# A change to a kernel

A Trainium2 kernel in raw Bass. Each change is traced through the code before it is run; then its result is given, and at the end why.

## The inputs

From the reference program:

~~~python
kernel_name = 'mk_perceiver_d1_seqx_r4_bc1ea7'
~~~

The reference program's inputs, by name, type and shape:

~~~text
x: float32 [32, 64, 256]
ctx_768: float32 [32, 1601, 192]
L0_xattn_w_q: float32 [256, 1024]
L0_xattn_w_kv: float32 [192, 2048]
L0_xattn_w_out: float32 [1024, 256]
L0_xattn_b_out: float32 [256]
L0_attn_time_decay: float32 [256]
L0_attn_time_first: float32 [256]
L0_attn_time_mix_key: float32 [1, 1, 256]
L0_attn_time_mix_value: float32 [1, 1, 256]
L0_attn_time_mix_receptance: float32 [1, 1, 256]
L0_attn_Wk: float32 [256, 256]
L0_attn_Wv: float32 [256, 256]
L0_attn_Wr: float32 [256, 256]
L0_attn_Wo: float32 [256, 256]
L0_attn_bo: float32 [256]
L0_ffn_w1: float32 [256, 1024]
L0_ffn_b1: float32 [1024]
L0_ffn_w2: float32 [1024, 256]
L0_ffn_b2: float32 [256]
~~~

## The kernel

This version passes the check below. Parts that the changes do not touch are left out, as marked.

~~~python
import numpy as np
import concourse.bass as bass
from concourse import mybir
from contextlib import ExitStack
F32 = mybir.dt.float32
F32R = mybir.dt.float32r
ALU = mybir.AluOpType
ACT = mybir.ActivationFunctionType
AX = mybir.AxisListType
P = 128
NB, NQ, DM = 32, 64, 256
NKV, DC = 1601, 192
NH, DH = 16, 64
INNER = NH * DH
HQ = NH * NQ
TOK = NB * NQ
TT = TOK // P
DCB = DC - P
SCALE = DH ** -0.5
EPS = 1e-5
def bits(ap):
    return ap.bitcast(F32)
# ... lines 23 to 27 left out
def project_queries(nc, x, w_q, wkT, qk_dram):
    KB = DM // P
    NC, CT = 4, TOK // 4
    CB = CT // NQ
    HP = NH // 2
    NSTG = 4
    PPB = HP // NSTG
    with ExitStack() as ctx:
        sb = lambda name, shape, dt=F32: ctx.enter_context(nc.sbuf_tensor("p1_" + name, shape, dt))
        pb = lambda name, shape: ctx.enter_context(nc.psum_tensor("p1_" + name, shape, F32))
        sem = lambda name: ctx.enter_context(nc.semaphore("p1_" + name))
# ... lines 39 to 54 left out
        x_in, wq_in, wk_in = sem("x_in"), sem("wq_in"), sem("wk_in")
# ... lines 56 to 61 left out
        stored = [sem(f"stored{i}") for i in range(NSTG)]
# ... lines 63 to 66 left out
        def _(sp):
            sp.dma_start(xt[:, :, :], x.rearrange("(t b) q d -> (b q) t d", b=P // NQ)).then_inc(x_in, 16)
# ... lines 69 to 71 left out
            with sp.Fori(0, NC) as c:
                for i in range(NSTG):
# ... lines 74 to 76 left out
                    for buf, rows in zip(staged[i], (slice(0, P), slice(P, DC))):
                        dst = qk_dram[bass.ds(c * CB, CB), rows, cols].rearrange("b c n -> c b n")
                        sp.dma_start(dst, buf[:, :, :, :].rearrange("p b h q -> p b (h q)")).then_inc(stored[i], 16)
# ... lines 80 to 82 left out
        def _(pool):
            identity(nc, pool, ident, ident_done)
            pool.wait_ge(wq_hi_done, 1)
            nc.gpsimd.tensor_tensor(wq_lo[:, :, :], wq[:, :, :], bits(wq_hi[:, :, :]), ALU.subtract).then_inc(wq_lo_done, 1)
            pool.wait_ge(wk_hi_done, 1)
            nc.gpsimd.tensor_tensor(wks_lo[:, :, :], wks[:, :, :], bits(wks_hi[:, :, :]), ALU.subtract).then_inc(wk_lo_done, 1)
        def evacuate(eng, scalar, c, j, first):
            i, jj = divmod(j, PPB)
            buf_a, buf_b = staged[i]
            for r in range(2):
                eng.wait_ge(qk_ready, c * NH + (2 * j + r + 1))
                if not first and jj == 0 and r == 0:
                    eng.wait_ge(stored[i], c * 32)
# ... lines 96 to 98 left out
                if scalar:
                    nc.scalar.activation(dst, src, ACT.Copy).then_inc(evac_act, 1)
# ... lines 101 to 103 left out
        def _(act):
            act.wait_ge(wq_in, 16)
            nc.scalar.activation(wq_hi[:, :, :], wq[:, :, :], ACT.Copy).then_inc(wq_hi_done, 1)
            act.wait_ge(stat_done, TT + TT + 1)
            nc.scalar.activation(std[:, 1, :], std[:, 0, :], ACT.Sqrt).then_inc(std_done, 1)
            act.wait_ge(wk_in, 32)
            nc.scalar.activation(wks_hi[:, :, :], wks[:, :, :], ACT.Copy).then_inc(wk_hi_done, 1)
            def x_hi(n):
                c, k = divmod(n, KB)
                act.wait_ge(tp_ready, n + 1)
                nc.scalar.activation(xT_hi[:, k, c * CT:(c + 1) * CT], tp[n % 2][:, :], ACT.Copy).then_inc(tp_hi, 1)
            def chunk(c, first):
                for j in range(HP):
                    act.wait_ge(q_ready, c * HP + (j + 1))
                    if not first or j >= 2:
                        act.wait_ge(qk_ready, c * NH + 2 * (j - 1))
                    s = stack[:, j % 2]
                    nc.scalar.activation(s[0:DH, 0, :], qp[j % 2][0:DH, :], ACT.Copy, scale=SCALE)
                    nc.scalar.activation(s[DH:P, 1, :], qp[j % 2][DH:P, :], ACT.Copy, scale=SCALE).then_inc(stack_hi, 1)
                    if j >= 1:
                        evacuate(act, True, c, j - 1, first)
                    elif not first:
                        evacuate(act, True, c - 1, HP - 1, False)
                    if first and j + AHEAD < NT:
                        x_hi(j + AHEAD)
# ... lines 129 to 135 left out
        def _(dve):
            dve.wait_ge(x_in, 16)
# ... lines 138 to 142 left out
            dve.wait_ge(stat_done, 2 * TT)
            nc.vector.tensor_scalar(std[:, 0, :], mv[:, :, 1], EPS, None, ALU.add).then_inc(stat_done, 1)
            dve.wait_ge(std_done, 1)
            newton_rstd(nc, dve, std, std_done)
            for t in range(TT):
                nc.vector.tensor_scalar(xt[:, t, :], xt[:, t, :], mv[:, t, 0:1], std[:, 3, t:t + 1],
                                        ALU.subtract, ALU.mult).then_inc(xn_done, 1)
            def x_lo(n):
# ... lines 151 to 153 left out
                nc.vector.tensor_tensor(xT_lo[:, k, cols], tp[n % 2][:, :], bits(xT_hi[:, k, cols]), ALU.subtract).then_inc(tp_lo, 1)
            def chunk(c, first):
                for j in range(HP):
                    dve.wait_ge(stack_hi, c * HP + (j + 1))
                    s, q = stack[:, j % 2], qp[j % 2]
                    nc.vector.scalar_tensor_tensor(s[DH:P, 0, :], q[0:DH, :], SCALE, bits(s[0:DH, 0, :]), ALU.mult, ALU.subtract)
                    nc.vector.scalar_tensor_tensor(s[0:DH, 1, :], q[DH:P, :], SCALE, bits(s[DH:P, 1, :]), ALU.mult,
                                                   ALU.subtract).then_inc(stack_lo, 1)
                    if j >= 1:
                        evacuate(dve, False, c, j - 1, first)
                    elif not first:
                        evacuate(dve, False, c - 1, HP - 1, False)
                    if first and j + AHEAD < NT:
                        x_lo(j + AHEAD)
# ... lines 168 to 174 left out
        def _(pe):
# ... lines 176 to 186 left out
            def q_pair(c, j, first):
# ... lines 188 to 194 left out
                terms = [(wh, xh, k) for k in range(KB) for wh, xh in ((wq_hi, xT_hi), (wq_lo, xT_hi), (wq_hi, xT_lo))]
# ... lines 196 to 214 left out
            def chunk(c, first, last):
                for j in range(HP):
                    if first and j + AHEAD < NT:
                        transposes(j + AHEAD)
                    if j + 1 < HP:
                        q_pair(c, j + 1, first)
                    elif not last:
                        q_pair(c + 1, 0, False)
                    qk_pair(c, j, first)
# ... lines 224 to 226 left out
            chunk(0, True, False)
            with pe.Fori(1, NC - 1) as c:
                chunk(c, False, False)
            chunk(NC - 1, False, True)
def newton_rstd(nc, dve, std, std_done):
    nc.vector.reciprocal(std[:, 2, :], std[:, 1, :]).then_inc(std_done, 1)
    dve.wait_ge(std_done, 2)
    nc.vector.tensor_tensor(std[:, 2, :], std[:, 2, :], std[:, 0, :], ALU.mult).then_inc(std_done, 1)
    dve.wait_ge(std_done, 3)
    nc.vector.tensor_tensor(std[:, 1, :], std[:, 1, :], std[:, 2, :], ALU.add).then_inc(std_done, 1)
# ... lines 237 to 239 left out
    nc.vector.tensor_scalar(std[:, 3, :], std[:, 2, :], 2.0, None, ALU.mult).then_inc(std_done, 1)
    dve.wait_ge(std_done, 6)
def attend(nc, ctx_in, ctxT_in, qk_dram, o_dram):
    G, R = 4, 32
    KT = -(-NKV // P)
    GK = KT * R
    PW = G * GK
    LG = (NKV - (G - 1) * GK) // R
    SB = HQ // P
    STEPS = SB * NB
    SPB = 2
    SPP = SPB * SB
    PPB = SB // 2
    LAG = 4
    OB = DC // R
    CW = NKV + NKV % 2
    C = 400
    CHUNKS = [(0, C), (C, 2 * C), (2 * C, 3 * C), (3 * C, CW)]
    CHALF = [(0, 2 * C), (2 * C, CW)]
    MID = 2 * C
    PLACE = [512 - C, 512, 3 * 512 - C, 3 * 512]
    UPPER, LOWER = slice(0, DCB), slice(DCB, P)
    ROWS_B = [(UPPER, LOWER), (LOWER, UPPER)]
    THALF = [(0, 6), (6, KT)]
    MOVES = 16 * G * G
    with ExitStack() as ctx:
        sb = lambda name, shape, dt=F32: ctx.enter_context(nc.sbuf_tensor("p2_" + name, shape, dt))
        pb = lambda name, shape: ctx.enter_context(nc.psum_tensor("p2_" + name, shape, F32))
        sem = lambda name: ctx.enter_context(nc.semaphore("p2_" + name))
        raw = sb("raw", [P, KT, DC])
        stage = sb("stage", [P, 2, HQ])
        nat = [sb(f"nat{i}", [P, KT, 2 * DC], F32R) for i in range(2)]
        ct_hi = [sb(f"ct_hi{i}", [P, 2, CW], F32R) for i in range(2)]
        ct_lo = [sb(f"ct_lo{i}", [P, CW], F32R) for i in range(2)]
        q_hi = [sb(f"q_hi{i}", [P, 2, HQ], F32R) for i in range(2)]
        q_lo = [sb(f"q_lo{i}", [P, 2, HQ], F32R) for i in range(2)]
        prob = sb("prob", [P, PW])
# ... lines 277 to 288 stand in the diff
        ct_a_hi_done, ct_a_done = sem("ct_a_hi_done"), sem("ct_a_done")
        ct_b_hi_done, ct_b_done = sem("ct_b_hi_done"), sem("ct_b_done")
        q_hi_done, q_done = sem("q_hi_done"), sem("q_done")
        nat_hi_done, nat_done = sem("nat_hi_done"), sem("nat_done")
        left_ready, scores_ready = sem("left_ready"), sem("scores_ready")
        halfmax_done, max_done = sem("halfmax_done"), sem("max_done")
        exp_left, exp_done = sem("exp_left"), sem("exp_done")
        rowtot_done, rinv_done = sem("rowtot_done"), sem("rinv_done")
# ... lines 297 to 303 stand in the diff
        first_q = turned[:, 1:3, :].rearrange("p s n -> p (s n)")[:, 0:2 * HQ].rearrange("p (k n) -> p k n", n=HQ)
        first_b = turned[:, 3, 0:CW]
        by_step = lambda t: t.rearrange("p (i s x) -> p s i x", s=SB, x=R)
        stepped = lambda t: t.rearrange("p (s i x) -> p s i x", i=G, x=R)
        by_tile = lambda slot, t0, t1: landed[:, slot, :, t0:t1, :].rearrange("p i t x -> p t i x")
        def passes(eng, body):
            body(0, True, False)
            with eng.Fori(1, NB // SPB - 1) as r:
                body(r, False, False)
            body(NB // SPB - 1, False, True)
        @block.sync
        def _(sp):
            def load_raw(n):
                src = ctx_in[bass.ds(n, 1), :, :].rearrange("a k c -> (a k) c")
                for g in reversed(range(G)):
                    tiles = KT if g < G - 1 else LG
                    rows = src[g * GK:g * GK + tiles * R, :].rearrange("(t x) c -> x t c", x=R)
                    sp.dma_start(raw[g * R:(g + 1) * R, 0:tiles, :], rows).then_inc(raw_in, 16)
                tail = (G - 1) * GK + LG * R
                sp.dma_start(raw[(G - 1) * R:(G - 1) * R + NKV - tail, LG, :], src[tail:NKV, :]).then_inc(raw_in, 16)
            def load_ct_a(n, h, dst):
                lo, hi = CHALF[h]
                hi = min(hi, NKV)
                src = ctxT_in[bass.ds(n, 1), :, lo:hi].rearrange("a c k -> (a c) k")
                sp.dma_start(dst[:, 0:hi - lo], src[0:P, :]).then_inc(ct_a_in[h], 16)
            def load_ct_b(n, h, dst):
                lo, hi = CHALF[h]
                hi = min(hi, NKV)
                src = ctxT_in[bass.ds(n, 1), :, lo:hi].rearrange("a c k -> (a c) k")
                sp.dma_start(dst[0:DCB, 0:hi - lo], src[P:DC, :]).then_inc(ct_b_in[h], 16)
                sp.dma_start(dst[DCB:P, 0:hi - lo], src[P:DC, :]).then_inc(ct_b_in[h], 16)
            def load_qk(n, h, dst):
# ... lines 336 to 338 left out
                else:
                    sp.dma_start(dst[0:DCB], src[P:DC, :]).then_inc(qk_in[1], 16)
                    sp.dma_start(dst[DCB:P], src[P:DC, :]).then_inc(qk_in[1], 16)
            def move(m, par, fresh):
                sp.wait_ge(turned_done, m * 2 + 2)
                if not fresh:
                    sp.wait_ge(pt_lo_done, m * 4 - 4)
                slots = slice(2 * par, 2 * par + 2)
                for i in range(G):
                    for g in range(G):
                        dst = landed[g * R:(g + 1) * R, slots, i, :, :].rearrange("p s t x -> p s (t x)")
                        sp.dma_start(dst, turned[i * R:(i + 1) * R, slots, g * GK:(g + 1) * GK]).then_inc(moved[par], 16)
            def store(b, half):
                sp.wait_ge(o_done, b * SB + (half + 1) * (SB // 2))
                w = SB // 2
                dst = o_dram[bass.ds(b, 1), :, :].rearrange("a (k x) (i n) -> i x (a k) n", x=R, i=G)
                for i in range(G):
                    src = o_t[i * R:(i + 1) * R, :, half * w:(half + 1) * w, :].rearrange("p k s x -> p k (s x)")
                    sp.dma_start(dst[i, :, :, half * w * R:(half + 1) * w * R], src).then_inc(stored[half], 16)
            def body(r, first, last):
                for u in range(SPB):
# ... lines 360 to 403 left out
            store(NB - 1, 0)
            store(NB - 1, 1)
            for s in stored:
                sp.wait_ge(s, 16 * G * NB)
        @block.gpsimd
        def _(pool):
# ... lines 410 to 414 left out
            nc.gpsimd.memset(raw[(G - 1) * R:P, :, :], 0.0).then_inc(padded, 1)
            pool.wait_ge(padded, 5)
            def low(p, slot):
                for h, (t0, t1) in enumerate(THALF):
                    pool.wait_ge(pt_hi_done, p * 2 + (h + 1))
                    nc.gpsimd.tensor_tensor(pt_lo[:, t0:t1, :, :], by_tile(slot, t0, t1), bits(pt_hi[:, t0:t1, :, :]),
                                            ALU.subtract).then_inc(pt_lo_done, 1)
            def prepare(n, u, par, ends):
                if u in (0, 1) and not ends:
                    lo, hi = CHALF[u]
                    pool.wait_ge(ct_a_hi_done, n * 2 + (3 + u))
                    nc.gpsimd.tensor_tensor(ct_lo[1 - par][:, lo:hi], stage[:, u, 0:hi - lo], bits(ct_hi[1 - par][:, 0, lo:hi]),
                                            ALU.subtract).then_inc(ct_a_done, 1)
                if u in (3, 4) and not ends:
                    pool.wait_ge(q_hi_done, n * 2 + u)
                    nc.gpsimd.tensor_tensor(stepped(q_lo[1 - par][:, u - 3, :]), by_step(stage[:, u - 3, :]),
                                            bits(stepped(q_hi[1 - par][:, u - 3, :])), ALU.subtract).then_inc(q_done, 1)
                if u in (6, 7) and not ends:
                    lo, hi = CHALF[u - 6]
                    pool.wait_ge(ct_b_hi_done, n * 2 + (u - 3))
                    pool.wait_ge(pt_lo_done, (n * SB + u - LAG) * 2 + 2)
                    for c in (2 * (u - 6), 2 * (u - 6) + 1):
                        (c0, c1), rows = CHUNKS[c], ROWS_B[c % 2][1]
                        dst = ct_hi[1 - par][rows, 1, c0:c1]
                        nc.gpsimd.tensor_tensor(dst, stage[rows, u - 6, c0 - lo:c1 - lo], bits(dst), ALU.subtract).then_inc(ct_b_done, 1)
                    pool.wait_ge(ct_b_done, n * 4 + (2 * u - 6))
            def prepare_nat(n, h, par):
# ... lines 442 to 444 left out
                nc.gpsimd.tensor_tensor(x[:, t0:t1, DC:2 * DC], raw[:, t0:t1, :], bits(x[:, t0:t1, 0:DC]),
                                        ALU.subtract).then_inc(nat_done, 1)
            def body(r, first, last):
                for j in range(SPP):
                    u, n, par = j % SB, r * SPB + j // SB, j // SB
                    begins, ends = first and j < SB, last and j >= SB
                    if not (first and j < LAG):
                        low(r * SPP + (j - LAG), j % 4)
                    prepare(n, u, par, ends)
                    if u == 2 and not begins:
                        prepare_nat(n, 1, par)
                    if u == 5 and not ends:
                        prepare_nat(n + 1, 0, 1 - par)
            passes(pool, body)
            for j in range(LAG):
# ... lines 460 to 471 stand in the diff
                    act.wait_ge(acc_ready, p)
                for t0, t1 in THALF:
                    nc.scalar.activation(pt_hi[:, t0:t1, :, :], by_tile(slot, t0, t1), ACT.Copy).then_inc(pt_hi_done, 1)
            def prepare(n, u, par, ends):
                if u in (0, 1) and not ends:
                    lo, hi = CHALF[u]
                    act.wait_ge(ct_a_in[u], n * 16 + 32)
                    nc.scalar.activation(ct_hi[1 - par][:, 0, lo:hi], stage[:, u, 0:hi - lo], ACT.Copy).then_inc(ct_a_hi_done, 1)
                if u in (3, 4) and not ends:
                    act.wait_ge(qk_in[u - 3], (n * 16 + 32) * (u - 2))
                    nc.scalar.activation(stepped(q_hi[1 - par][:, u - 3, :]), by_step(stage[:, u - 3, :]), ACT.Copy).then_inc(q_hi_done, 1)
                if u in (6, 7) and not ends:
                    lo, hi = CHALF[u - 6]
                    act.wait_ge(ct_b_in[u - 6], n * 32 + 64)
                    nc.scalar.activation(ct_hi[1 - par][:, 1, lo:hi], stage[:, u - 6, 0:hi - lo], ACT.Copy).then_inc(ct_b_hi_done, 1)
            def prepare_nat(n, h, par, fresh):
                t0, t1 = THALF[h]
                act.wait_ge(raw_in, n * 80 + 80)
                if not fresh:
                    act.wait_ge(acc_ready, n * SB - SB)
                nc.scalar.activation(nat[par][:, t0:t1, 0:DC], raw[:, t0:t1, :], ACT.Copy).then_inc(nat_hi_done, 1)
            def step(r, j, first):
                s, par = r * SPP + j, j % 2
                act.wait_ge(max_done, s + 1)
                if not (first and j == 0):
                    act.wait_ge(turned_done, s)
                for h, (lo, hi, at, done) in enumerate(((0, MID, PLACE[0], exp_left), (MID, NKV, PLACE[2], exp_done))):
                    nc.scalar.activation(prob[:, lo:hi], scores[:, at:at + hi - lo], ACT.Exp, bias=negmax[:, par:par + 1],
# ... lines 500 to 506 stand in the diff
                    high(p, (r * (SPP // 4) + j // 4) * MOVES, j % 4, first and j == LAG)
            def body(r, first, last):
                for j in range(SPP):
                    u, n, par = j % SB, r * SPB + j // SB, j // SB
                    begins, ends = first and j < SB, last and j >= SB
                    raise_high(r, j, first)
                    drain(r, j, first)
                    prepare(n, u, par, ends)
                    if u == 2 and not begins:
                        prepare_nat(n, 1, par, first and j < 2 * SB)
                    if u == 5 and not ends:
                        prepare_nat(n + 1, 0, 1 - par, begins)
                    step(r, j, first)
            for h in range(2):
                act.wait_ge(ct_a_in[h], 16)
            nc.scalar.activation(ct_hi[0][:, 0, :], first_a, ACT.Copy).then_inc(ct_a_hi_done, 2)
            for k in range(2):
                act.wait_ge(qk_in[k], 16 * (k + 1))
                nc.scalar.activation(stepped(q_hi[0][:, k, :]), by_step(first_q[:, k, :]), ACT.Copy).then_inc(q_hi_done, 1)
            for h in range(2):
                act.wait_ge(ct_b_in[h], 32)
            nc.scalar.activation(ct_hi[0][:, 1, :], first_b, ACT.Copy).then_inc(ct_b_hi_done, 2)
            act.wait_ge(raw_in, 80)
            nc.scalar.activation(nat[0][:, :, 0:DC], raw[:, :, :], ACT.Copy).then_inc(nat_hi_done, 2)
            act.wait_ge(padded, 5)
            passes(act, body)
            for j in range(LAG + 1):
                drain(NB // SPB, j, False)
                if j < LAG:
# ... lines 536 to 560 stand in the diff
                nc.vector.tensor_reduce(halfmax[:, par, 1:2], scores[:, PLACE[2]:PLACE[2] + NKV - MID], AX.X, ALU.max,
# ... lines 562 to 568 stand in the diff
                nc.vector.transpose(turned[:, j % 4, :], prob[:, :]).then_inc(turned_done, 1)
                nc.vector.tensor_reduce(rowtot[:, par:par + 1], rowsum[:, par, :], AX.X, ALU.add).then_inc(rowtot_done, 1)
                dve.wait_ge(rowtot_done, s + 1)
                nc.vector.reciprocal(rinv[:, j % SB:j % SB + 1], rowtot[:, par:par + 1]).then_inc(rinv_done, 1)
            def body(r, first, last):
                for j in range(SPP):
                    step(r, j, first)
            dve.wait_ge(ct_a_hi_done, 2)
            nc.vector.tensor_tensor(ct_lo[0][:, :], first_a, bits(ct_hi[0][:, 0, :]), ALU.subtract).then_inc(ct_a_done, 2)
            for k in range(2):
                dve.wait_ge(q_hi_done, k + 1)
                nc.vector.tensor_tensor(stepped(q_lo[0][:, k, :]), by_step(first_q[:, k, :]), bits(stepped(q_hi[0][:, k, :])),
                                        ALU.subtract).then_inc(q_done, 1)
            dve.wait_ge(ct_b_hi_done, 2)
            for c, (c0, c1) in enumerate(CHUNKS):
                dst = ct_hi[0][ROWS_B[c % 2][1], 1, c0:c1]
                nc.vector.tensor_tensor(dst, first_b[ROWS_B[c % 2][1], c0:c1], bits(dst), ALU.subtract).then_inc(ct_b_done, 1)
            dve.wait_ge(nat_hi_done, 2)
# ... lines 587 to 593 stand in the diff
                s, b, par = r * SPP + j, r * SPB + j // SB, j // SB
                if j % SB == 0:
# ... lines 596 to 615 stand in the diff
                p, b, x = r * SPP + k, r * SPB + k // SB, nat[k // SB % 2]
                if not (first and k < 2):
                    pe.wait_ge(acc_read, p - 1)
                for h, (t0, t1) in enumerate(THALF):
                    if k % SB == 0:
# ... lines 621 to 630 stand in the diff
                    step_scores(r, j, first)
                    if not (first and j < LAG):
                        product(r, j, first)
            passes(pe, body)
            for j in range(LAG):
                product(NB // SPB, j, False)
def attention_output(nc, w_kv, w_out, b_out, x, o_dram, resid):
    NC, CT = 4, TOK // 4
    CB, CTT = CT // NQ, CT // P
    HP = NH // 2
    DEEP = 4
    W = 2 * NQ
    with ExitStack() as ctx:
        sb = lambda name, shape, dt=F32: ctx.enter_context(nc.sbuf_tensor("p3_" + name, shape, dt))
        pb = lambda name, shape: ctx.enter_context(nc.psum_tensor("p3_" + name, shape, F32))
        sem = lambda name: ctx.enter_context(nc.semaphore("p3_" + name))
# ... lines 647 to 650 left out
        bias = sb("bias", [P, DM])
        oa = [sb(f"oa{i}", [P, CB, W]) for i in range(DEEP)]
        ob = [sb(f"ob{i}", [DCB, CB, W]) for i in range(DEEP)]
        oa_hi = [sb(f"oa_hi{i}", [P, CB, W], F32R) for i in range(DEEP)]
        oa_lo = [sb(f"oa_lo{i}", [P, CB, W], F32R) for i in range(DEEP)]
        ob_both = [sb(f"ob_both{i}", [P, CB, W], F32R) for i in range(DEEP)]
        at_hi, at_lo = sb("at_hi", [P, HP, CT], F32R), sb("at_lo", [P, HP, CT], F32R)
        vp = [pb(f"vp{i}", [P, CT]) for i in range(2)]
        yp = [pb(f"yp{i}", [P, 512]) for i in range(2)]
        w_in, wo_in, x_in, b_in = sem("w_in"), sem("wo_in"), sem("x_in"), sem("b_in")
        o_in = [sem(f"o_in{i}") for i in range(DEEP)]
        zeroed, lo_zeroed, w_hi_done, w_lo_done, biased = sem("zeroed"), sem("lo_zeroed"), sem("w_hi"), sem("w_lo"), sem("biased")
        oa_hi_done, ob_hi_done, oa_lo_done, ob_lo_done = sem("oa_hi"), sem("ob_hi"), sem("oa_lo"), sem("ob_lo")
# ... lines 664 to 666 left out
        def over_chunks(eng, chunk):
            chunk(0, True, False)
            with eng.Fori(1, NC - 1) as c:
                chunk(c, False, False)
            chunk(NC - 1, False, True)
        def split_next(c, j, last, split):
            if j + DEEP < HP:
                split(c, j + DEEP)
            elif not last:
                split(c + 1, j + DEEP - HP)
        @block.sync
        def _(sp):
            sp.dma_start(wv[:, 0, :], w_kv[0:P, INNER:2 * INNER]).then_inc(w_in, 16)
            for half in (slice(0, DCB), slice(DCB, P)):
                sp.dma_start(wv[half, 1, :], w_kv[P:DC, INNER:2 * INNER]).then_inc(w_in, 16)
            def load(c, j, fresh):
                if not fresh:
                    sp.wait_ge(oa_lo_done, c * HP + (j - DEEP + 1))
                    sp.wait_ge(ob_lo_done, c * HP + (j - DEEP + 1))
                src = o_dram[bass.ds(c * CB, CB), :, j * W:(j + 1) * W]
                for dst, rows in ((oa[j % DEEP], slice(0, P)), (ob[j % DEEP], slice(P, DC))):
                    sp.dma_start(dst[:, :, :], src[:, rows, :].rearrange("b c n -> c b n")).then_inc(o_in[j % DEEP], 16)
            for j in range(DEEP):
                load(0, j, True)
            sp.dma_start(wo[:, :, :], w_out.rearrange("(j p) n -> p j n", p=P)).then_inc(wo_in, 16)
            sp.dma_start(resid[:, :, :], x.rearrange("(t b) q d -> (b q) t d", b=P // NQ)).then_inc(x_in, 16)
            sp.dma_start(bias[:, :], b_out.rearrange("(a n) -> a n", a=1).partition_broadcast(P)).then_inc(b_in, 16)
            for j in range(DEEP, HP):
                load(0, j, False)
            with sp.Fori(1, NC) as c:
                for j in range(HP):
                    load(c, j, False)
# ... lines 699 to 721 stand in the diff
        @block.scalar
        def _(act):
            act.wait_ge(w_in, 48)
            act.wait_ge(zeroed, 1)
            for blk in range(2):
                for r in range(2):
                    dst, src = wv_place(wv_hi, blk, r)
                    nc.scalar.activation(dst, src, ACT.Copy).then_inc(w_hi_done, 1)
            def split(c, j, fresh=False):
                i = j % DEEP
                act.wait_ge(o_in[i], c * (HP // DEEP * 32) + (j // DEEP + 1) * 32)
                if not fresh:
                    act.wait_ge(v_ready, c * HP + (j - DEEP + 1))
                nc.scalar.activation(oa_hi[i][:, :, :], oa[i][:, :, :], ACT.Copy).then_inc(oa_hi_done, 1)
                nc.scalar.activation(ob_both[i][0:DCB], ob[i][:, :, :], ACT.Copy).then_inc(ob_hi_done, 1)
            def chunk(c, first, last):
                for j in range(HP):
                    act.wait_ge(v_ready, c * HP + (j + 1))
                    if j == 0 and not first:
                        act.wait_ge(y_ready, c * CTT)
                    nc.scalar.activation(at_hi[:, j, :], vp[j % 2][:, :], ACT.Copy).then_inc(at_hi_done, 1)
                    split_next(c, j, last, split)
            for j in range(DEEP):
                split(0, j, True)
            act.wait_ge(wo_in, 16)
            nc.scalar.activation(wo_hi[:, :, :], wo[:, :, :], ACT.Copy).then_inc(w_hi_done, 1)
            over_chunks(act, chunk)
        @block.vector
        def _(dve):
            nc.vector.memset(bits(wv_lo[:, :, :, :, :]), 0.0).then_inc(lo_zeroed, 1)
            dve.wait_ge(lo_zeroed, 1)
            for blk in range(2):
                for r in range(2):
                    dst, src = wv_place(wv_lo, blk, r)
                    hi, _ = wv_place(wv_hi, blk, r)
                    dve.wait_ge(w_hi_done, blk * 2 + r + 1)
# ... lines 758 to 763 stand in the diff
            def chunk(c, first, last):
                for j in range(HP):
                    dve.wait_ge(at_hi_done, c * HP + (j + 1))
                    nc.vector.tensor_tensor(at_lo[:, j, :], vp[j % 2][:, :], bits(at_hi[:, j, :]),
                                            ALU.subtract).then_inc(at_lo_done, 1)
                    split_next(c, j, last, split)
                for t in range(CTT):
                    if t == 0:
                        dve.wait_ge(biased, CTT if first else TT)
                    dve.wait_ge(y_ready, c * CTT + (t + 1))
                    tile = resid[:, bass.ds(c * CTT + t, 1), :].rearrange("p a d -> p (a d)")
                    nc.vector.tensor_tensor(tile, yp[t % 2][:, 0:DM], tile, ALU.add).then_inc(y_added, 1)
            for j in range(DEEP):
                split(0, j)
            dve.wait_ge(w_hi_done, 5)
            nc.vector.tensor_tensor(wo_lo[:, :, :], wo[:, :, :], bits(wo_hi[:, :, :]), ALU.subtract).then_inc(w_lo_done, 1)
            over_chunks(dve, chunk)
        @block.tensor
        def _(pe):
            def values(c, j, first):
                i = j % DEEP
                pe.wait_ge(oa_lo_done, c * HP + (j + 1))
# ... lines 786 to 788 left out
                terms = []
                for r in range(2):
                    h = slice(r * NQ, (r + 1) * NQ)
                    a_hi, a_lo, b_both = oa_hi[i][:, :, h], oa_lo[i][:, :, h], ob_both[i][:, :, h]
                    terms += [(wv_hi[:, 0, j, r, :], a_hi), (wv_lo[:, 0, j, r, :], a_hi), (wv_hi[:, 0, j, r, :], a_lo),
                              (wv_hi[:, 1, j, r, :], b_both), (wv_lo[:, 1, j, r, :], b_both)]
                for m, (w, o) in enumerate(terms):
                    last = nc.tensor.matmul(vp[j % 2][:, :].rearrange("p (b q) -> p b q", q=NQ), w, o,
                                            start=m == 0, stop=m == len(terms) - 1)
                last.then_inc(v_ready, 1)
            def output(c, t, first):
# ... lines 800 to 803 left out
                tok = slice(t * P, (t + 1) * P)
                for j in range(HP):
                    if t == 0 and j == HP - 1:
                        pe.wait_ge(at_lo_done, (c + 1) * HP)
                    for m, (a, w) in enumerate(((at_hi, wo_hi), (at_hi, wo_lo), (at_lo, wo_hi))):
# ... lines 809 to 811 left out
            def chunk(c, first, last):
                for j in range(HP):
                    values(c, j, first)
                if first:
                    pe.wait_ge(w_lo_done, 5)
                for t in range(CTT):
                    output(c, t, first)
            pe.wait_ge(w_lo_done, 4)
            over_chunks(pe, chunk)
def mix_and_feed(nc, channels, squares, bo, w1, b1_cols, w2, b2, resid, out):
    NC, CT = 4, TOK // 4
    CB, CTT = CT // NQ, CT // P
# ... lines 824 to 827 left out
    BR = 33
    with ExitStack() as ctx:
        sb = lambda name, shape, dt=F32: ctx.enter_context(nc.sbuf_tensor("p4_" + name, shape, dt))
        pb = lambda name, shape: ctx.enter_context(nc.psum_tensor("p4_" + name, shape, F32))
        sem = lambda name: ctx.enter_context(nc.semaphore("p4_" + name))
# ... lines 833 to 845 left out
        bias_raw, bias = sb("bias_raw", [BR, 2, DM]), sb("bias", [BR, 2, DM], F32R)
# ... lines 847 to 853 left out
        parts = [sb(f"parts{m}", [P, 3, CTT]) for m in range(2)]
# ... lines 855 to 868 left out
        sq_in, ch_in, b_in, w1_in, w2_in = sem("sq_in"), sem("ch_in"), sem("b_in"), sem("w1_in"), sem("w2_in")
# ... lines 870 to 881 left out
        y_ready, y_added, stored = sem("y_ready"), sem("y_added"), sem("stored")
# ... lines 883 to 887 left out
        def fresh(c):
# ... lines 889 to 898 left out
        def _(sp):
# ... lines 900 to 906 left out
            for n, v in enumerate((bo, b2)):
                for row in (0, BR - 1):
                    sp.dma_start(bias_raw[row:row + 1, n, :], v.rearrange("(a n) -> a n", a=1)).then_inc(b_in, 16)
            out_v = out.rearrange("(c u b) q d -> (b q) (c u) d", b=P // NQ, u=CTT)
            with sp.Fori(0, NC) as c:
                sp.wait_ge(y_added, (c + 1) * CTT)
                sp.dma_start(out_v[:, bass.ds(c * CTT, CTT), :], resid[:, bass.ds(c * CTT, CTT), :]).then_inc(stored, 16)
            sp.wait_ge(stored, NC * 16)
        @block.gpsimd
        def _(pool):
# ... lines 917 to 925 left out
            nc.gpsimd.memset(bits(ones[:, :]), 1.0).then_inc(ones_done, 1)
            def mixed_sub(c):
                for n in range(NM):
                    k, m = n // 3, n % 3
                    pool.wait_ge(mix_hi, c * NM + (n + 1))
                    nc.gpsimd.tensor_tensor(mixed_lo[:, m, k, :], mixed[:, m, :, :].rearrange("p b q -> p (b q)"),
                                            bits(mixed_hi[:, m, k, :]), ALU.subtract).then_inc(mix_lo, 1)
            def wkv_sub(c):
                for o in range(KB):
                    pool.wait_ge(wkv_hi_done, c * KB + (o + 1))
                    nc.gpsimd.tensor_tensor(wkv_lo[:, o, :], wkv[o][:, :], bits(wkv_hi[:, o, :]), ALU.subtract).then_inc(wkv_lo_done, 1)
            def feed_sub(c):
                for k in range(KB):
                    pool.wait_ge(tp_read[1], c * KB + (k + 1))
                    nc.gpsimd.tensor_tensor(zT_lo[:, k, :], zT[:, k, :], bits(zT_hi[:, k, :]), ALU.subtract).then_inc(zT_lo_done, 1)
            def hidden_sub(c):
                for f in range(FB):
# ... lines 943 to 945 left out
                    nc.gpsimd.tensor_tensor(hid_lo[:, f, :], hid[f % 2][:, :], bits(hid_hi[:, f, :]), ALU.subtract).then_inc(hid_lo_done, 1)
            def run(i, stages):
# ... lines 948 to 955 left out
                if isinstance(i, int) and i == -2:
                    pool.wait_ge(w2_hi_done, 1)
                    nc.gpsimd.tensor_tensor(w2_lo[:, :, :], w2_raw, bits(w2_hi[:, :, :]), ALU.subtract).then_inc(w2_lo_done, 1)
            passes(pool, run)
        @block.scalar
        def _(act):
            def first_weights():
# ... lines 963 to 965 left out
                nc.scalar.activation(td[:, 1, :], td[:, 0, :], ACT.Exp, scale=-1.0).then_inc(td_act, 1)
                act.wait_ge(sq_in, 64)
                nc.scalar.activation(sqT_hi[:, :, :, :], square, ACT.Copy).then_inc(sq_hi_done, 1)
# ... lines 969 to 1166 left out
        def _(pe):
# ... lines 1168 to 1180 left out
            def mixing(c, o):
# ... lines 1182 to 1189 left out
                for m in range(3):
                    terms = [t for k in range(KB) for t in split_terms(sqT_hi[:, m, k, cols], sqT_lo[:, m, k, cols],
# ... lines 1192 to 1195 left out
            def out_tile(t, which, blocks, a_hi, a_lo, w_hi, w_lo, ready):
                tok = slice(t * P, (t + 1) * P)
                terms = [(ones[:, :], bias[:, which, :])]
# ... lines 1199 to 1214 left out
            def feed_in(c, blocks):
                for f in blocks:
# ... lines 1217 to 1223 left out
                    terms = [t for k in range(KB) for t in split_terms(w1_hi[:, k, cols], w1_lo[:, k, cols],
# ... lines 1225 to 1270 left out
    columns = lambda vectors: np.stack([np.asarray(v).reshape(-1, P) for v in vectors]).transpose(2, 0, 1)
# ... lines 1272 to 1287 left out
def perceiver_layer(nc, t, qk_dram, o_dram, out):
    project_queries(nc, t["x"], t["w_q"], t["wkT"], qk_dram)
    attend(nc, t["ctx"], t["ctxT"], qk_dram, o_dram)
    with nc.sbuf_tensor("resid", [P, TT, DM], F32) as resid:
        attention_output(nc, t["w_kv"], t["w_out"], t["b_out"], t["x"], o_dram, resid)
        mix_and_feed(nc, t["channels"], t["squares"], t["bo"], t["w1"], t["b1"], t["w2"], t["b2"], resid, out)
~~~

## The check

Each version is built for the chip and then run in the instruction-level simulator with its race detector on. The run must end, and the outputs must be finite and agree with the reference within bounds. A version can fail by a data race, a semaphore race, a deadlock, NaN or inf, wrong values, a read of memory that it has not written, or a refusal by the build. The simulator fills memory that was never written with NaN and refuses most reads of bytes that still belong to an earlier tile.

## Change 1, to the kernel above

~~~diff
--- before.py
+++ after.py
@@ -277,12 +277,12 @@
         turned = sb("turned", [P, 4, PW])
         landed = sb("landed", [P, 4, G, KT, R])
         pt_hi, pt_lo = sb("pt_hi", [P, KT, G, R], F32R), sb("pt_lo", [P, KT, G, R], F32R)
-        part, o_q = sb("part", [P, DC]), sb("o_q", [P, DC])
+        o_sum, o_q = sb("o_sum", [P, DC]), sb("o_q", [P, DC])
         o_t = sb("o_t", [P, OB, SB, R])
         halfmax, negmax = sb("halfmax", [P, 2, 2]), sb("negmax", [P, 2])
         rowsum, rowtot, rinv = sb("rowsum", [P, 2, 2]), sb("rowtot", [P, 2]), sb("rinv", [P, SB])
         scores = pb("scores", [P, 2048])
-        acc = [pb(f"acc{i}", [P, 512]) for i in range(2)]
+        acc = [pb(f"acc{i}", [P, 2, 512]) for i in range(2)]
         raw_in = sem("raw_in")
         ct_a_in, ct_b_in, qk_in = ([sem(f"{x}_in{i}") for i in range(2)] for x in ("ct_a", "ct_b", "qk"))
         padded = sem("padded")
@@ -297,7 +297,7 @@
         turned_done = sem("turned_done")
         moved = [sem("moved0"), sem("moved1")]
         pt_hi_done, pt_lo_done = sem("pt_hi_done"), sem("pt_lo_done")
-        acc_ready, part_done, acc_read, o_done = sem("acc_ready"), sem("part_done"), sem("acc_read"), sem("o_done")
+        acc_ready, acc_read, o_scaled, o_done = sem("acc_ready"), sem("acc_read"), sem("o_scaled"), sem("o_done")
         stored = [sem("stored0"), sem("stored1")]
         block = ctx.enter_context(nc.Block())
         first_a = turned[:, 0, 0:CW]
@@ -460,12 +460,12 @@
                 low(STEPS + j - LAG, j % 4)
         @block.scalar
         def _(act):
-            def half_out(p, ring, par, fresh):
-                act.wait_ge(acc_ready, p + 1)
+            def scale_out(p, ring, fresh):
+                act.wait_ge(acc_read, p + 1)
                 act.wait_ge(rinv_done, p + 1)
                 if not fresh:
-                    act.wait_ge(acc_read, p)
-                nc.scalar.activation(part[:, :], acc[par][:, DC:2 * DC], ACT.Copy, scale=rinv[:, ring:ring + 1]).then_inc(part_done, 1)
+                    act.wait_ge(o_done, p)
+                nc.scalar.activation(o_q[:, :], o_sum[:, :], ACT.Copy, scale=rinv[:, ring:ring + 1]).then_inc(o_scaled, 1)
             def high(p, count, slot, fresh):
                 act.wait_ge(moved[slot // 2], count)
                 if not fresh:
@@ -500,7 +500,7 @@
                                          accum_out=rowsum[:, par, h:h + 1]).then_inc(done, 1)
             def drain(r, j, first):
                 if not (first and j < LAG + 1):
-                    half_out(r * SPP + (j - LAG - 1), (j - LAG - 1) % SB, (j - LAG - 1) % 2, first and j == LAG + 1)
+                    scale_out(r * SPP + (j - LAG - 1), (j - LAG - 1) % SB, first and j == LAG + 1)
             def raise_high(r, j, first):
                 if not (first and j < LAG):
                     p = r * SPP + (j - LAG)
@@ -536,25 +536,28 @@
                     raise_high(NB // SPB, j, False)
         @block.vector
         def _(dve):
-            def out(p, ring, par, fresh_half, first):
-                dve.wait_ge(part_done, p + 1)
-                if not first:
-                    dve.wait_ge(o_done, p)
-                nc.vector.scalar_tensor_tensor(o_q[:, :], acc[par][:, 0:DC], rinv[:, ring:ring + 1], part[:, :], ALU.mult,
-                                               ALU.add).then_inc(acc_read, 1)
-                dve.wait_ge(acc_read, p + 1)
-                if fresh_half is not None:
-                    dve.wait_ge(stored[ring // (SB // 2)], fresh_half)
-                nc.vector.transpose(o_t[:, :, ring, :], o_q[:, :].rearrange("p (k x) -> p k x", x=R)).then_inc(o_done, 1)
-            def drain(r, j, first):
+            def sum_out(r, j, first):
+                if first and j < LAG + 1:
+                    return
+                k = j - LAG - 1
+                p = r * SPP + k
+                dve.wait_ge(acc_ready, p + 1)
+                if not (first and k == 0):
+                    dve.wait_ge(o_scaled, p)
+                parts = acc[k % 2][:, :, 0:2 * DC].rearrange("p b (h c) -> p c b h", c=DC)
+                nc.vector.tensor_reduce(o_sum[:, :], parts, AX.XY, ALU.add).then_inc(acc_read, 1)
+            def turn_out(r, j, first):
                 if first and j < LAG + 1:
                     return
                 k = j - LAG - 1
                 ring, batch = k % SB, k // SB
-                fresh = ring % (SB // 2) != 0 or (first and batch == 0)
-                out(r * SPP + k, ring, k % 2, None if fresh else (r * SPB + batch) * (16 * G), first and k == 0)
+                dve.wait_ge(o_scaled, r * SPP + (k + 1))
+                if ring % (SB // 2) == 0 and not (first and batch == 0):
+                    dve.wait_ge(stored[ring // (SB // 2)], (r * SPB + batch) * (16 * G))
+                nc.vector.transpose(o_t[:, :, ring, :], o_q[:, :].rearrange("p (k x) -> p k x", x=R)).then_inc(o_done, 1)
             def step(r, j, first):
                 s, par = r * SPP + j, j % 2
+                sum_out(r, j, first)
                 dve.wait_ge(left_ready, s + 1)
                 nc.vector.tensor_reduce(halfmax[:, par, 0:1], scores[:, PLACE[0]:PLACE[0] + MID], AX.X, ALU.max, negate=True).then_inc(halfmax_done, 1)
                 dve.wait_ge(scores_ready, s + 1)
@@ -562,7 +565,7 @@
                                         negate=True).then_inc(halfmax_done, 1)
                 dve.wait_ge(halfmax_done, s * 2 + 2)
                 nc.vector.tensor_reduce(negmax[:, par:par + 1], halfmax[:, par, :], AX.X, ALU.min).then_inc(max_done, 1)
-                drain(r, j, first)
+                turn_out(r, j, first)
                 dve.wait_ge(exp_done, s + 1)
                 if not (first and j < 4):
                     dve.wait_ge(moved[j // 2 % 2], (r * (SPP // 4) + j // 4) * MOVES)
@@ -587,7 +590,8 @@
             nc.vector.tensor_tensor(nat[0][:, :, DC:2 * DC], raw[:, :, :], bits(nat[0][:, :, 0:DC]), ALU.subtract).then_inc(nat_done, 2)
             passes(dve, body)
             for j in range(LAG + 1):
-                drain(NB // SPB, j, False)
+                sum_out(NB // SPB, j, False)
+                turn_out(NB // SPB, j, False)
         @block.tensor
         def _(pe):
             def step_scores(r, j, first):
@@ -596,20 +600,21 @@
                     pe.wait_ge(ct_a_done, b * 2 + 2)
                     pe.wait_ge(q_done, b * 2 + 2)
                     pe.wait_ge(ct_b_done, b * 4 + 4)
-                q = lambda t, k: t[par][:, k, (j % SB) * P:(j % SB + 1) * P]
+                at = slice((j % SB) * P, (j % SB + 1) * P)
+                terms = ((q_hi[par][:, 0, at], ct_hi[par][:, 0, :]), (q_lo[par][:, 0, at], ct_hi[par][:, 0, :]),
+                         (q_hi[par][:, 0, at], ct_lo[par]), (q_hi[par][:, 1, at], ct_hi[par][:, 1, :]),
+                         (q_lo[par][:, 1, at], ct_hi[par][:, 1, :]))
+                whole = len(terms) - 1
                 for h in range(2):
                     if not (first and j == 0):
                         pe.wait_ge(exp_done if h else exp_left, s)
-                    for c in (2 * h, 2 * h + 1):
-                        lo, hi = CHUNKS[c]
-                        ct_a, ct_b, ct_al = (t[:, lo:hi] for t in (ct_hi[par][:, 0, :], ct_hi[par][:, 1, :], ct_lo[par]))
-                        terms = ((q(q_hi, 0), ct_a), (q(q_lo, 0), ct_a), (q(q_hi, 0), ct_al), (q(q_hi, 1), ct_b))
-                        for m, (w, x) in enumerate(terms):
-                            nc.tensor.matmul(scores[:, PLACE[c]:PLACE[c] + hi - lo], w, x, start=m == 0, stop=False)
-                    for c in (2 * h, 2 * h + 1):
-                        (lo, hi), rows = CHUNKS[c], ROWS_B[c % 2][0]
-                        last = nc.tensor.matmul(scores[:, PLACE[c]:PLACE[c] + hi - lo], q(q_lo, 1)[rows], ct_hi[par][rows, 1, lo:hi],
-                                                start=False, stop=True)
+                    even, odd = 2 * h, 2 * h + 1
+                    for n in range(2 * whole + 1):
+                        for rows, mine, other in ((UPPER, even, odd), (LOWER, odd, even)):
+                            c, m = (mine, n) if n <= whole else (other, n - whole - 1)
+                            (lo, hi), (w, x) = CHUNKS[c], terms[m]
+                            last = nc.tensor.matmul(scores[:, PLACE[c]:PLACE[c] + hi - lo], w[rows], x[rows, lo:hi], start=n == 0,
+                                                    stop=n == 2 * whole, skip_group_check=True)
                     last.then_inc(scores_ready if h else left_ready, 1)
             def product(r, j, first):
                 k = j - LAG
@@ -621,10 +626,11 @@
                         pe.wait_ge(nat_done, b * 2 + (h + 1))
                     pe.wait_ge(pt_lo_done, p * 2 + (h + 1))
                     for t in range(t0, t1):
-                        nc.tensor.matmul(acc[k % 2][:, 0:2 * DC], pt_hi[:, t, :, :].rearrange("p i x -> p (i x)"), x[:, t, :], start=t == 0, stop=False,
-                                         skip_group_check=True)
-                        last = nc.tensor.matmul(acc[k % 2][:, 0:DC], pt_lo[:, t, :, :].rearrange("p i x -> p (i x)"), x[:, t, 0:DC], start=False,
-                                                stop=t == KT - 1, skip_group_check=True)
+                        for w, width in ((pt_hi, 2 * DC), (pt_lo, DC)):
+                            for i, rows in enumerate((UPPER, LOWER)):
+                                last = nc.tensor.matmul(acc[k % 2][:, i, 0:width], w[rows, t, :, :].rearrange("p i x -> p (i x)"),
+                                                        x[rows, t, 0:width], start=t == 0 and w is pt_hi, stop=t == KT - 1 and w is pt_lo,
+                                                        skip_group_check=True)
                 last.then_inc(acc_ready, 1)
             def body(r, first, last):
                 for j in range(SPP):
@@ -699,23 +705,10 @@
         @block.gpsimd
         def _(pool):
             nc.gpsimd.memset(bits(wv_hi[:, :, :, :, :]), 0.0).then_inc(zeroed, 1)
-            def split(c, j):
-                i = j % DEEP
-                pool.wait_ge(oa_hi_done, c * HP + (j + 1))
-                nc.gpsimd.tensor_tensor(oa_lo[i][:, :, :], oa[i][:, :, :], bits(oa_hi[i][:, :, :]),
-                                        ALU.subtract).then_inc(oa_lo_done, 1)
-            def chunk(c, first, last):
-                for j in range(HP):
-                    split_next(c, j, last, split)
-                    if first:
-                        if j == 0:
-                            pool.wait_ge(x_in, 16)
-                            pool.wait_ge(b_in, 16)
-                        for t in range(j * TT // HP, (j + 1) * TT // HP):
-                            nc.gpsimd.tensor_tensor(resid[:, t, :], resid[:, t, :], bias[:, :], ALU.add).then_inc(biased, 1)
-            for j in range(DEEP):
-                split(0, j)
-            over_chunks(pool, chunk)
+            pool.wait_ge(x_in, 16)
+            pool.wait_ge(b_in, 16)
+            for t in range(TT):
+                nc.gpsimd.tensor_tensor(resid[:, t, :], resid[:, t, :], bias[:, :], ALU.add).then_inc(biased, 1)
         def wv_place(dst, blk, r):
             half = slice(r * DH, (r + 1) * DH)
             return dst[:, blk, :, r, half], wv[:, blk, :].rearrange("p (j r d) -> p j r d", r=2, d=DH)[:, :, r, :]
@@ -758,6 +751,8 @@
                     nc.vector.tensor_tensor(dst, src, bits(hi), ALU.subtract).then_inc(w_lo_done, 1)
             def split(c, j):
                 i = j % DEEP
+                dve.wait_ge(oa_hi_done, c * HP + (j + 1))
+                nc.vector.tensor_tensor(oa_lo[i][:, :, :], oa[i][:, :, :], bits(oa_hi[i][:, :, :]), ALU.subtract).then_inc(oa_lo_done, 1)
                 dve.wait_ge(ob_hi_done, c * HP + (j + 1))
                 nc.vector.tensor_tensor(ob_both[i][DCB:P], ob[i][:, :, :], bits(ob_both[i][0:DCB]),
                                         ALU.subtract).then_inc(ob_lo_done, 1)
~~~

### Trace

1. Hunks in order.
   - `part` becomes `o_sum`, and each `acc[i]` grows from [P,512] to [P,2,512].
   - `part_done` is replaced by `o_scaled`.
   - ScalarE `half_out` becomes `scale_out`, reading `o_sum` and writing `o_q`; its `drain` calls it.
   - VectorE `out` splits into `sum_out` (start of the step) and `turn_out` (the old drain's place); the tail calls both.
   - `step_scores` issues 64-row matmuls over UPPER and LOWER into `scores`.
   - `product` issues 64-row matmuls into `acc[..][:, i, ..]`.
   - In `attention_output`, the `oa_lo` split moves from GpSimd to VectorE, and GpSimd keeps the 16 bias adds.

2. PSUM size. `scores` is 2048 fp32 = 8 KiB, which is 4 banks. Each `acc` is 1024 fp32 = 4 KiB, so two take 4 banks. The total is 16 KiB, exactly 8 banks. `o_sum` has the size of `part`. Space closes.

3. Operands of `sum_out`. `acc[k % 2][:, :, 0:2 * DC]` rearranged to `p c b h` is [128,192,2,2], with steps 1, 512 and 192. Reducing XY leaves [128,192], the shape of `o_sum`. Four pieces are summed: both row halves of the first 192 columns and of the second 192. Scaling by `rinv` afterwards equals the old `acc*rinv + part`. There is one tensor input from PSUM and the output is fp32 in SBUF. The operand is legal and the sum is right.

4. Who writes `acc`? For t=0 and `pt_hi`, `start` is true for i=0 and for i=1, each in its own bank, 384 columns wide. `pt_lo` then adds onto columns 0:192. KT = 13, so t=12 with `pt_lo` carries stop. UPPER always writes bank i=0 and LOWER always bank i=1. The two row tiles never share a bank here.

5. Does the new output chain order its buffers?
   - Product p waits `acc_read` >= p-1, so the sum of p-2, the previous user of that parity, is done.
   - `sum_out` p waits `acc_ready` >= p+1 and `o_scaled` >= p, so `o_sum` has been read.
   - `scale_out` waits `acc_read` p+1, `rinv_done` p+1 and `o_done` p, so `o_q` has been turned.
   - `turn_out` waits `o_scaled` p+1.
   - First trip: j=5, k=0, p=0 skips the two reuse waits. Next, p=1 waits for 1. Middle trip r=1, j=0: k=-5, p=11, parity 1, ring 3. Tail j=4: p=NB*8-1=255.
   - `rinv[ring]` is rewritten at s=p+8, after `turn_out` of p+3 has waited for `o_scaled`.
   Every reuse has a wait.

6. Can the earlier `sum_out` deadlock? At step s VectorE needs product s-5. PE issues that in its step s-1, needing `pt_lo` of s-5 from GpSimd, which needs ScalarE `raise_high` at s-1. That needs moves of a pair transposed at step s-4 at the latest. ScalarE drain at s-1 needs only `sum_out` of s-6, at the start of VectorE step s-1. `turn_out` at s needs ScalarE drain at s, which precedes that engine's wait on `max_done` s+1. Its `stored` wait has the old thresholds at the old place; the sp order is in lines left out. In the tail, `raise_high(j-1)` precedes `drain(j)`. No cycle appears.

7. The dropped ScalarE wait `acc_ready, p + 1` is now implied through `acc_read`, because VectorE waits for it before the reduce. The `ct_hi` and `q_hi` rewrites on ScalarE therefore keep their order after PE's earlier steps.

8. Arithmetic of `step_scores`. `whole` = 4, so n runs 0..8. For n=0..4 UPPER takes the even chunk and LOWER the odd, terms 0..4. For n=5..8 they swap, terms 0..3. Term 4 (`q_lo`, index 1) is thus used only on UPPER for even and LOWER for odd, matching the old `ROWS_B[c % 2][0]`; the other half of `ct_hi[.,1]` holds the low part. The values are the same set of products. `start` at n=0 clears each chunk's own bank. `left_ready` rides on the last matmul, and the Trainium skill on TensorE says matmuls complete in program order, so one increment suffices.

9. Banks of `scores`. `PLACE` = [112, 512, 1136, 1536]; chunk 0 is columns 112..512 in bank 0, chunk 1 is 512..912 in bank 1, chunk 2 is bank 2, chunk 3 (402 wide) is bank 3. In one n, UPPER and LOWER write different banks. Is that so across successive n? For h=0:
   - n=4: UPPER writes bank 0, then LOWER writes bank 1.
   - n=5: UPPER writes bank 1, then LOWER writes bank 0.
   LOWER of n=4 and UPPER of n=5 are neighbours on the queue, occupy different row groups, and both write bank 1 on all 128 partitions. Nothing stands between them: no `wait_ge`, no semaphore.

10. Does queue order close it? The skill's TensorE page says matmuls in different row groups run concurrently, with starts about 4 ns apart. Start and end order is monotone, but that does not say one write has ended before the next begins. UPPER n=5 follows UPPER n=4 in its row group, while LOWER n=4, started slightly later, is still emitting about 400 columns' tail. The PSUM page says different row tiles cannot access one bank at the same time, that software must synchronise them, and that such writes raise the collision error. The same holds for h=1: LOWER n=4 and UPPER n=5 both write bank 3.

11. Did the old code have this pair? It issued full 128-row matmuls, then one UPPER matmul into the even bank and one LOWER into the odd, so two half tiles never met in a bank. At the new h boundary, n=8 writes banks 1 and 0, then n=0 of h=1 writes 2 and 3: disjoint. Into `product`, the acc banks are disjoint too. The swap is the only unordered meeting point.

12. Phase 3. VectorE `split` waits `oa_hi_done` c*HP+j+1; ScalarE raised it after `v_ready` c*HP+j-3, so PE has left `oa_lo[i]`. `oa_lo_done` has one incrementer. VectorE's four first splits depend only on ScalarE splits, issued before `wo_in`. ScalarE splits j+4 after `at_hi`, VectorE after `at_lo`: same order, no cycle. GpSimd waits `x_in` and `b_in` and adds 16 tiles; `biased` thresholds 4 and 16 still hold.

13. Weighing. The output chain, the score terms and the phase 3 move hold. The unsynchronised swap at n=4 to n=5 remains, met in the first scores step on every run. Whether the checker treats adjacent row tiles as ordered by the queue is the uncertainty; by the stated hardware rule they are not. The forecast is a PSUM bank conflict in `scores`.

Verdict before the run: it fails with a data race (chance of passing: 42 in 100).

### Result

The version failed with a data race.

~~~text
PsumBankConflict: PSUM bank conflict (core 0): PE WRITE(p2_scores) and the earlier PE WRITE(p2_scores) both use PSUM bank 1, partitions 0-31, and nothing orders them: the earlier instruction is PE instruction #490 and engine PE is only synchronized with PE instructions through #480. PSUM collision: two Tensor Engine matmuls from different row tiles (stationary operands at SBUF partitions 64 and 0, tiling mode 64x128) write the same PSUM bank quadrant (partitions 0-127 and 0-127) without ordering. The PE array runs different row tiles of one tiling mode concurrently; on trn2 this is NRT error 1004 (PSUM_COLLISION) at 4 or more fp32 columns per matmul and silently wrong sums at 1-2 columns.
Prior Instruction I-4469 :  PE Matmult out=[dt.float32@p2_scores_set+512:[[2048, 128], [1, 400]]] in=[dt.float32r@p2_ct_hi0_set+207058:[[3204, 64], [1, 400]], dt.float32r@p2_q_lo0_set+132096:[[2048, 64], [1, 128]]] start_tensor_calc=False stop_tensor_calc=False tile_size=(64, 128) tile_position=(64, 0) 
Current Instruction I-4470 :  PE Matmult out=[dt.float32@p2_scores_set+512:[[2048, 128], [1, 400]]] in=[dt.float32r@p2_ct_hi0_set+400:[[3204, 64], [1, 400]], dt.float32r@p2_q_hi0_set:[[2048, 64], [1, 128]]] start_tensor_calc=False stop_tensor_calc=False tile_size=(64, 128) tile_position=(0, 0) 
~~~

## Trying a fix

Steps 9 and 10 found it. PE instruction #490, I-4469, is LOWER at n=4 with `q_lo` and `ct_hi0` row 64; I-4470 is UPPER at n=5. Both write bank 1. PE must wait for its own n=4 matmuls before the rows swap chunks, in both halves.

~~~diff
--- before.py
+++ after.py
@@ -291,5 +291,5 @@
         q_hi_done, q_done = sem("q_hi_done"), sem("q_done")
         nat_hi_done, nat_done = sem("nat_hi_done"), sem("nat_done")
-        left_ready, scores_ready = sem("left_ready"), sem("scores_ready")
+        left_ready, scores_ready, swap_ready = sem("left_ready"), sem("scores_ready"), sem("swap_ready")
         halfmax_done, max_done = sem("halfmax_done"), sem("max_done")
         exp_left, exp_done = sem("exp_left"), sem("exp_done")
@@ -616,4 +616,7 @@
                             last = nc.tensor.matmul(scores[:, PLACE[c]:PLACE[c] + hi - lo], w[rows], x[rows, lo:hi], start=n == 0,
                                                     stop=n == 2 * whole, skip_group_check=True)
+                        if n == whole:
+                            last.then_inc(swap_ready, 1)
+                            pe.wait_ge(swap_ready, s * 2 + (h + 1))
                     last.then_inc(scores_ready if h else left_ready, 1)
             def product(r, j, first):
~~~

The increment rides on LOWER at n=4, the last matmul before the swap, so the wait covers both row tiles. Each step adds two increments, and its thresholds are 2s+1 and 2s+2; the total is 512. Only PE raises the semaphore, and always before the matching wait, so no cycle arises. The remaining risks are a checker that needs an increment from UPPER too, and a later fault in the new output chain that the early stop hid. Chance of passing: 86 in 100.

The patched version passed the check.

The run confirms that a wait on `swap_ready` in each half orders the row tiles before they swap chunks; the patched version was not run on a chip. It cures the fault and keeps the 64-row tiles and the new output chain. It gives up the overlap between the n=4 and n=5 matmuls, twice per step. No run tested the `product`, output-chain or phase 3 hunks alone, so none is proven singly.

## Why change 1 failed

The deciding rule is the one in the Trainium skill's PSUM page: TensorE writes from different row tiles of one tiling mode may not use one bank and quadrant without ordering. Before the change, full 128-row matmuls did most of the work, and the single half-tile matmul of each chunk had its bank to itself among half tiles.

A chip would meet the fault too: the PSUM page reports error 1004 at 4 or more columns, and these matmuls have 400.

The trace in hindsight. The decisive steps are 9 and 10, which refuse queue order as protection. Step 11 rightly finds that the old code never had two half tiles in one bank.

Step 6 says ScalarE's drain at s-1 "needs only `sum_out` of s-6". In fact `scale_out` for p = s-6 also waits `rinv_done` >= s-5 and `o_done` >= s-6. Both come from earlier VectorE steps, so its no-cycle finding stands, and the patched version ran to its end. The sp order, which is not printed, stays untraced in that step.

The result settles the doubt in step 13 about whether queue order counts between row tiles: it does not.

To carry over. When full-row matmuls are split into row tiles, list the banks that each row tile writes, and wherever two different row tiles of one tiling mode write one bank and quadrant, require that the earlier write has completed before the later one is issued, or give each row tile its own bank.
